# A change to a kernel

A Trainium2 kernel in raw Bass. Each change is traced through the code before it is run; then its result is given, and at the end why.

## The inputs

From the reference program:

~~~python
kernel_name = 'mk_conv_preact_d2_conv_nchw256_75f7cd'
~~~

The reference program's inputs, by name, type and shape:

~~~text
x: float32 [4, 256, 64, 64]
L0_conv_Wq: float32 [32, 256]
L0_conv_bq: float32 [32]
L0_conv_Wk: float32 [32, 256]
L0_conv_bk: float32 [32]
L0_conv_Wv: float32 [256, 256]
L0_conv_bv: float32 [256]
L0_conv_gamma: float32 [1]
L1_conv_w1: float32 [32, 256]
L1_conv_b1: float32 [32]
L1_conv_g1: float32 [32]
L1_conv_be1: float32 [32]
L1_conv_m1: float32 [32]
L1_conv_v1: float32 [32]
L1_conv_w2: float32 [256, 528]
L1_conv_b2: float32 [256]
L1_conv_g2: float32 [256]
L1_conv_be2: float32 [256]
L1_conv_m2: float32 [256]
L1_conv_v2: float32 [256]
~~~

## The kernel

This version passes the check below. Parts that the changes do not touch are left out, as marked.

~~~python
from contextlib import ExitStack
import concourse.bass as bass
from concourse import mybir
B, C, HW = 4, 256, 4096
CK = C // 8
MID = 32
PAIRS = MID * (MID + 1) // 2
P = 128
CH = 512
NCH = HW // CH
NT = HW // P
QT = CH // P
H2 = C // P
# ... lines 14 to 20 left out
F16_TOP = 2.0 ** 15
QK_TOP = 2.0 ** 14
M_ROWS = (2.0 ** 14, 2.0 ** 3)
LO = 2.0 ** 11
EXP_SHIFT = 8.0
SLOTS = 3
LEAD = 5
GRING = 10
RING = 4
# ... lines 30 to 36 stand in the diff
    ALU = mybir.AluOpType
    AX = mybir.AxisListType.X
    ctx = ExitStack()
    with ctx:
        def sb(name, shape, dt):
            return ctx.enter_context(nc.sbuf_tensor(name, shape, dt))
        def sem(name):
            return ctx.enter_context(nc.semaphore(name))
        xb = [sb(f"xb{i}", [P, H2, HW], f32) for i in range(2)]
# ... lines 46 to 59 left out
        nm = sb("nm", [P, QT], f32)
        mw = sb("mw", [P, 5, QT], f32)
        r1 = sb("r1", [P, QT], f32)
        r2 = sb("r2", [P, QT], f32)
        r3 = sb("r3", [P, QT], f32)
        mrow = sb("mrow", [P, QT, P], f16)
        rinv = sb("rinv", [P, QT], f32)
        ot = sb("ot", [P, QT, C], f32)
# ... lines 68 to 80 left out
        turned = nc.dram_tensor("turned", (2, 2 * MID, CH), f32)
        over_l = htl[:].rearrange("p t c -> p (t c)").bitcast(f32)
        over_h = hth[:].rearrange("p t c -> p (t c)")
        yb = [yb0[:], over_l[:, 0:CH]]
        qh = [qh0[:], over_h[:, 0:5 * CH].rearrange("p (g n) -> p g n", g=5)]
        ql = [ql0[:], over_h[:, 5 * CH:9 * CH].rearrange("p (g n) -> p g n", g=4)]
        yst = [over_h[:, (9 + i) * CH:(10 + i) * CH] for i in range(2)]
# ... lines 88 to 95 left out
        vs = sb("vs", [P, V_N], f32)
# ... lines 97 to 117 left out
        acc = [ctx.enter_context(nc.psum_tensor(f"acc{i}", [P, CH], f32)) for i in range(QT)]
# ... lines 119 to 134 left out
        xh_ok, xn_ok, xl_ok = sem("xh_ok"), sem("xn_ok"), sem("xl_ok")
# ... lines 136 to 162 left out
        sel_in, sel_mm, yh_ok, yl_ok = sem("sel_in"), sem("sel_mm"), sem("yh_ok"), sem("yl_ok")
# ... lines 164 to 172 left out
        LASTB = B - 1
        SHARED = NCH * LASTB
# ... lines 175 to 182 left out
        for b_ in range(B):
            for j_ in range(NCH):
                if b_:
                    JOBS.extend(("second", b_ - 1, c) for c in NORMED[j_])
# ... lines 187 to 192 left out
        JOBS.extend(("second", LASTB, c) for c in range(NCH))
        JOB = {job: i for i, job in enumerate(JOBS)}
        def slot_of(job):
# ... lines 196 to 198 left out
            if kind == "second" and b < LASTB:
# ... lines 200 to 203 left out
        SHARED_OUT = [("second", LASTB, c) for c in range(2, NCH)]
# ... lines 205 to 216 left out
        def set_of(n):
            return 0 if n < SHARED else (n - SHARED) % 2
        def halves_set(n):
            return 1 if n == SHARED - 1 else set_of(n)
# ... lines 221 to 236 left out
        def key_tile(g):
            at = g // QT % GRING * CH + g % QT * P
            return slice(at, at + P)
        def z_half(n, h):
            if n >= SHARED:
                return zt[set_of(n)][:, h]
# ... lines 243 to 253 left out
        EARLY = [(t, c) for c in range(NCH) for t in range(QT)] + [(QT, c) for c in range(NCH)]
        AHEAD = len(EARLY)
        ALL = B * NT * NCH
        def value_bank(f):
            return acc[(f + 1) % QT] if 0 < f < 2 * NCH - 1 else tps[0]
        def h_bank(c, k):
            return acc[2 * (c % 2) + k]
# ... lines 261 to 267 left out
        def _(sp):
# ... lines 269 to 280 left out
            def spread(c):
                par, at = c % 2, slice(c * CH, (c + 1) * CH)
                sp.wait_ge(qk_hi, c + 1)
                sp.dma_start(fst[0:64, 0, at], qkh[par][0:64]).then_inc(fg_in[par], 16)
# ... lines 285 to 287 left out
                sp.dma_start(fst[64:96, 0, at], qkl[par][0:32]).then_inc(fg_in[par], 16)
                sp.dma_start(gst[32:64, keys_at(c)], qkl[par][64:96]).then_inc(fg_in[par], 16)
            def spread_two(b, c):
                sp.wait_ge(qk_hi, qk_made(b, c))
                for e in range(2):
                    at, to = slice((c + e) * CH, (c + e + 1) * CH), keys_at(b * NCH + c + e)
                    q, k = slice(64 * e, 64 * e + 32), slice(64 * e + 32, 64 * e + 64)
                    sp.dma_start(fst[0:32, b % 2, at], qkh0[q]).then_inc(fg_in[0], 16)
                    sp.dma_start(fst[32:64, b % 2, at], qkh0[q]).then_inc(fg_in[0], 16)
# ... lines 297 to 300 left out
                    sp.dma_start(fst[64:96, b % 2, at], qkl0[q]).then_inc(fg_in[0], 16)
                    sp.dma_start(gst[32:64, to], qkl0[k]).then_inc(fg_in[0], 16)
            def rotate(n):
# ... lines 304 to 309 left out
                for i in ((0, 1) if n % 2 else (1,)):
                    sp.dma_start(yb0[2 * MID * i:2 * MID * (i + 1)], turned[n % 2]).then_inc(rot_in, 16)
                first = n % 2 * 2 * MID * CH
# ... lines 313 to 317 left out
            def store(n, h):
# ... lines 319 to 323 left out
                sp.dma_start(ov[b, :, h, c * CH:(c + 1) * CH],
                             z_half(n, h)).then_inc(og_free if n < SHARED else og_last[set_of(n)], 16)
            for dst, src in ((vs[:], vec), (wqn, wq), (wkn, wk), (idn[:], ident), (gm[:], gmean)):
# ... lines 327 to 340 left out
            for b in range(B):
                passing = iter([use for use in THROUGH if use[1] == b + 1])
                for J in range(NCH):
# ... lines 344 to 365 left out
                    if b == LASTB and J == 1:
                        sp.wait_ge(p_free, LASTB * STEPS + 1)
                        sp.dma_start(selh, sel).then_inc(sel_in, 16)
# ... lines 369 to 378 left out
        def _(dve):
# ... lines 380 to 384 left out
            def vc(k, n=1, p=P):
                return vs[0:p, k:k + n]
# ... lines 387 to 405 left out
            def magnitude(o, v, least, step=s):
                step(V.scalar_tensor_tensor(o, v, -1.0, v, ALU.mult, ALU.max))
                step(V.tensor_scalar(o, o, least, None, ALU.add))
            def moments(layer, n):
# ... lines 410 to 419 left out
                V.tensor_tensor(gin[layer][:, :, 1], bag[layer][:, :, 1], gmq[layer][:], ALU.add).then_inc(gn_in, 1)
# ... lines 421 to 424 left out
            def variance(layer, par):
# ... lines 426 to 430 left out
                g(V.tensor_tensor(gv[:], gs[:, :, 1], gq[:], ALU.subtract))
                V.tensor_scalar(gv[:], gv[:], 0.0, GN_EPS, ALU.max, ALU.add).then_inc(gn_var, 1)
# ... lines 433 to 440 left out
            s(V.tensor_reduce(col(K_NQ), wqn, AX, ALU.add, apply_absolute_value=True))
            s(V.tensor_reduce(col(K_NK), wkn, AX, ALU.add, apply_absolute_value=True))
            magnitude(col(K_U, 2), vc(V_BQ, 2), TINY)
            s(V.tensor_tensor(col(K_NQ, 2), col(K_NQ, 2), col(K_U, 2), ALU.add))
# ... lines 445 to 453 left out
            s(V.tensor_reduce(col(K_RV, 2), wvn, AX, ALU.add, apply_absolute_value=True))
# ... lines 455 to 461 left out
            over_stats(V.tensor_scalar(col(K_RV, 2), col(K_RV, 2), TINY, GN_MAX / F16_TOP, ALU.add, ALU.mult))
# ... lines 463 to 465 left out
            over_stats(V.tensor_tensor(bqk[keys, :], vs[keys, V_BK:V_BK + 1], sc[keys, K_BB:K_BB + 1], ALU.mult))
# ... lines 467 to 471 left out
            over_stats(V.tensor_scalar(mw[:, 4], mw[:, 0], 0.0, col(K_C2), ALU.mult, ALU.add))
# ... lines 473 to 477 left out
            V.tensor_tensor(wqkT[:, 1], acc[0][:, 0:256].rearrange("p (h c) -> p h c", h=2), wqkT[:, 0], ALU.subtract)
            dve.wait_ge(set_act, 2)
            V.tensor_tensor(wvT[:, 1], acc[2][:].rearrange("p (h c) -> p h c", h=2), wvT[:, 0],
                            ALU.subtract).then_inc(set_dve, 1)
# ... lines 482 to 486 left out
            def second_weights():
                dve.wait_ge(w1_in, 32)
                s(V.tensor_scalar(col(K_W), vc(V_V1), BN_EPS, None, ALU.add))
                yield
                s(V.tensor_scalar(col(K_W + 1, 2), vc(V_V2, 2), BN_EPS, None, ALU.add))
# ... lines 492 to 496 left out
                s(V.tensor_scalar(col(K_MX, 2), col(K_MX, 2), TINY, 2.0 ** -14, ALU.add, ALU.mult))
# ... lines 498 to 503 left out
                s(V.tensor_reduce(col(K_RS1), w1n, AX, ALU.add, apply_absolute_value=True))
# ... lines 505 to 509 left out
                s(V.tensor_scalar(col(K_RS1), col(K_RS1), TINY, 2.0 ** -7, ALU.add, ALU.mult))
# ... lines 511 to 516 left out
                s(V.tensor_tensor(col(K_T1), vc(V_B1), vc(V_M1), ALU.subtract))
                s(V.scalar_tensor_tensor(col(K_T1), col(K_T1), col(K_INV1), vc(V_BE1), ALU.mult, ALU.add))
# ... lines 519 to 522 left out
                V.tensor_tensor(w1T[:, 1], tps[1][:, 0:256].rearrange("p (h c) -> p h c", h=2), w1T[:, 0], ALU.subtract)
                s(V.tensor_tensor(w2r[32:64, :], tps[1][32:64, C:2 * C], w2r[32:64, :], ALU.subtract))
# ... lines 525 to 531 left out
                s(V.tensor_tensor(w2T[:, 1, 0:2], tps[1][:].rearrange("p (g c) -> p g c", g=2), w2T[:, 0, 0:2],
                                  ALU.subtract))
                mark["part1"] = s.n
                yield
                s(V.tensor_tensor(col(K_YB), col(K_YB), col(K_U), ALU.add))
# ... lines 537 to 541 left out
                s(V.tensor_tensor(w2T[:, 1, 2:4], tps[1][:].rearrange("p (g c) -> p g c", g=2), w2T[:, 0, 2:4],
                                  ALU.subtract))
                mark["weights"] = s.n
                yield
                s(V.tensor_tensor(col(K_INV2, 2), vc(V_G2, 2), col(K_W + 1, 2), ALU.mult))
                s(V.tensor_tensor(t2[:], vc(V_B2, 2), vc(V_M2, 2), ALU.subtract))
                yield
                s(V.tensor_tensor(t2[:], t2[:], col(K_INV2, 2), ALU.mult))
                s(V.tensor_tensor(t2[:], t2[:], vc(V_BE2, 2), ALU.add))
# ... lines 551 to 559 left out
                s(V.tensor_scalar(col(K_AA), col(K_AA), LO ** 0.5, None, ALU.mult))
                yield
                s(V.tensor_tensor(col(K_T), col(K_AA), col(K_AA), ALU.mult))
                s(V.reciprocal(col(K_IA), col(K_T)))
                yield
                s(V.tensor_scalar(sc2[:], col(K_INV2, 2), col(K_IA), LO, ALU.mult, ALU.mult))
                s(V.tensor_tensor(col(K_T), col(K_INV1), col(K_RS1), ALU.mult))
                yield
                s(V.tensor_tensor(s1a[:], col(K_T), col(K_AA), ALU.mult))
                s(V.tensor_tensor(t1a[:], col(K_T1), col(K_AA), ALU.mult))
                mark["scales"] = s.n
# ... lines 571 to 577 stand in the diff
                if kind == "first" or kind != "second" and job not in VISIT:
                    dve.wait_ge(x_in[b % 2][c], 16 * (b // 2 + 1))
                if job in VISIT:
                    dve.wait_ge(xt_in, 16 * (VISIT[job] + 1))
                if k >= 2:
                    dve.wait_ge(xl_ok, k - 1)
                for h in range(1 if job in SHARED_OUT else H2):
                    src = xt[:, h] if job in VISIT else xb[b % 2][:, h, c * CH:(c + 1) * CH]
                    last = V.tensor_scalar(xn[:, k % 2, h], src, rstd[layer][:, h:h + 1], nbias[layer][:, h:h + 1],
                                           ALU.mult, ALU.add)
                last.then_inc(xn_ok, 1)
            def qk_low(b, c, bank):
# ... lines 590 to 593 left out
                V.scalar_tensor_tensor(qkl[par], bank[:], (bqk2 if b else bqk)[:], qkh[par], ALU.add,
                                       ALU.subtract).then_inc(qk_lo, 1)
            def value_low(b, f, t, bank):
                dve.wait_ge(h_hi, 2 * b * NCH + f + 1)
                V.tensor_tensor(htl[:, t:t + 2], bank[:].rearrange("p (t c) -> p t c", t=2), hth[:, t:t + 2, 0:C],
                                ALU.subtract).then_inc(h_lo, 1)
# ... lines 600 to 602 left out
            def step_piece(u):
                if u + AHEAD < ALL:
                    piece_max((u + AHEAD) // NCH % NT, u % NCH, 0)
            def tile_max(G):
                if G:
                    dve.wait_ge(m_rows, G)
                for par in range(2):
                    dve.wait_ge(t_free[par], filled[par])
                carry_wait()
                t = G % NCH * QT
                V.tensor_reduce(nm[:], mx[:, t:t + QT], AX, ALU.max, negate=True).then_inc(nm_ok, 1)
            def low_part(u):
# ... lines 615 to 622 stand in the diff
                        dve.wait_ge(p_free, (G + 1) * NT)
                    V.reciprocal(rinv[:, j:j + 1], acc[j][:, C:C + 1]).then_inc(rinv_ok, 1)
                    if j >= 2:
                        dve.wait_ge(rinv_ok, G * QT + j + 1)
                        V.tensor_scalar(ot[:, j], acc[j][:, 0:C], rinv[:, j:j + 1], None,
                                        ALU.mult).then_inc(ot_dve, 1)
            def finish(G, h, par):
                b, J = divmod(G, NCH)
                full(par)
                dve.wait_ge(bv_ok, G + 1)
                at = slice(J * CH, (J + 1) * CH)
                V.scalar_tensor_tensor(xb[b % 2][:, h, at], tps[par][:], vout[:, h:h + 1], xb[b % 2][:, h, at],
                                       ALU.mult, ALU.add).then_inc(t_free[par], 1)
# ... lines 636 to 645 left out
                        dve.wait_ge(xt_in, 16 * (VISIT[use] + 1))
                    else:
                        dve.wait_ge(x_in[b % 2][c], 16)
                src = xt[:, h] if use in VISIT else xb[b % 2][:, h, c * CH:(c + 1) * CH]
                ins = V.bn_stats(bst[0][:, h, c], src)
                if h == H2 - 1:
                    ins.then_inc(xt_free, 1)
            def product(n, grp):
                rows = rows_of(grp)
# ... lines 655 to 665 stand in the diff
                if grp < 4:
                    if grp == 0 and before(n) is not None:
                        dve.wait_ge(z_mm, 2 * (before(n) + 1))
                    V.scalar_tensor_tensor(ql[k][:, grp], qh[k][:, grp], -LO, product_at(n, grp), ALU.mult,
                                           ALU.add).then_inc(ql_ok, 1)
                else:
                    V.scalar_tensor_tensor(qh[k][64:96, 4], qh[k][64:96, 4], -LO, product_at(n, 4)[64:96, :],
                                           ALU.mult,
                                           ALU.add).then_inc(ql_ok, 1)
            def project():
                early = iter([(t, c, i % 2) for i, (t, c) in enumerate(EARLY)])
                made = 0
                for part in ORDER:
# ... lines 679 to 688 left out
                    if part[0] == "v":
                        c, k = part[1:]
                        value_low(0, 2 * c + k, c * QT + 2 * k, h_bank(c, k))
                    if part[0] == "max":
                        for _ in range(part[1]):
                            piece_max(*next(early))
                            made += 1
                            if made == QT * NCH:
                                tile_max(0)
# ... lines 698 to 704 stand in the diff
                        normed(("v", b, VORD[RING + f // 2]))
                    if f == 2:
                        finish(G - 1, 0, 1)
                    if f == 4:
                        finish(G - 1, 1, 1)
                    if f in (5, 6):
                        second_stats(G - 1, f - 5, 1)
                    if f == 9:
                        moments(1, b - 1)
# ... lines 714 to 716 left out
                        variance(1, 1)
                    if f == 15:
                        bias(second_norm(b - 1), 1)
            def attend(b):
                if b == 0:
                    low_part(0)
                for J in range(NCH):
                    G = b * NCH + J
                    n = (b - 1) * NCH + J
# ... lines 726 to 737 stand in the diff
                            next(weights)
                        if b and n >= 1 and t in (3, 4, 7, 10, 12):
                            product_low(n - 1, (3, 4, 7, 10, 12).index(t))
                        if J and t in (5, 8):
                            finish(G - 1, (t - 5) // 3, 1)
                        if J and t in (6, 9):
                            second_stats(G - 1, (t - 6) // 3, 1)
                        if b and t in (13, 18)[:len(NORMED[J])]:
                            if J == 0 and t == 13:
                                dve.wait_ge(gn_ok, second_norm(b - 1) + 1)
                            normed(("second", b - 1, NORMED[J][(13, 18).index(t)]))
# ... lines 749 to 752 left out
                        if b < LASTB and J in STATS:
                            for i, at in enumerate(STATS[J]):
                                if t in (at, at + 1):
                                    next_stats(b + 1, 3 * J + i, t - at)
# ... lines 757 to 764 left out
                                dve.wait_ge(gn_ok, first_norm(b + 1) + 1)
                        if b < LASTB and 2 <= J <= 5 and t == 27:
                            normed(("qk", b + 1, 2 * (J - 2)))
                        if b < LASTB and J == NCH - 1 and t in (13, 16, 19, 22):
                            normed(("v", b + 1, VORD[(13, 16, 19, 22).index(t)]))
            project()
            weights = second_weights()
            attend(0)
            for b in range(1, B):
# ... lines 774 to 780 stand in the diff
                second_stats(LG, h, h)
            moments(1, LASTB)
            product_low(SHARED - 1, 0)
            variance(1, 0)
            for grp in range(1, 3):
                product_low(SHARED - 1, grp)
            bias(second_norm(LASTB), 1)
            dve.wait_ge(gn_ok, second_norm(LASTB) + 1)
            normed(("second", LASTB, 0))
# ... lines 790 to 796 stand in the diff
            normed(("second", LASTB, 2))
# ... lines 798 to 805 stand in the diff
                product(n + 1, 0)
                if c + 3 < NCH:
                    normed(("second", LASTB, c + 3))
# ... lines 809 to 816 stand in the diff
            V.tensor_tensor(o, o, xb[LASTB % 2][:, 1, HW - CH:HW], ALU.add).then_inc(res_dve, 1)
        @block.gpsimd
        def _(pool):
            tt = nc.gpsimd.tensor_tensor
            nc.gpsimd.memset(exps[:, 0:3], -0.5)
            nc.gpsimd.memset(exps[:, 3:4], 0.5)
            nc.gpsimd.memset(mrow[:], 0.0)
            nc.gpsimd.memset(hth[:, :, C:C + 1], 1.0)
            for i in range(2):
                nc.gpsimd.memset(mw[:, i], M_ROWS[i])
                nc.gpsimd.memset(mw[:, 2 + i], 1 / M_ROWS[i])
            nc.gpsimd.memset(ones, 1.0).then_inc(set_pool, 1)
            pool.wait_ge(set_pool, 1)
            pool.wait_ge(set_dve, mark["ratio"])
            tt(sc[:, K_A:K_A + 1], sc[:, K_T:K_T + 1], exps[:, 3:4], ALU.pow).then_inc(set_pool, 1)
# ... lines 832 to 837 stand in the diff
                if job in BY_ACT:
                    pool.wait_ge(xa_ok, BY_ACT.index(job) + 1)
                else:
# ... lines 841 to 846 stand in the diff
            def value_bias(b, J):
                pool.wait_ge(x_in[b % 2][J], 16 * (b // 2 + 1))
                if (b, J) == (0, 0):
                    pool.wait_ge(set_dve, mark["gbv"])
                if b and J == 0:
                    made = "v", b, VORD[NCH - 1]
                    pool.wait_ge(xh_ok, JOB[made] + 1)
                    pool.wait_ge(xn_ok, BY_DVE[made])
                at = slice(J * CH, (J + 1) * CH)
                for h in range(H2):
                    last = nc.gpsimd.tensor_scalar(xb[b % 2][:, h, at], xb[b % 2][:, h, at], 1.0, gbv[:, h:h + 1],
                                                   ALU.mult, ALU.add)
                last.then_inc(bv_ok, 1)
            step = Steps(pool, m_pool)
            def split_max(n):
# ... lines 862 to 864 left out
                step(tt(r3[:], nm[:], mw[:, 4], ALU.add))
                step(tt(mrow[:, :, 96], r3[:], mw[:, 2], ALU.mult))
                step(tt(r2[:], mrow[:, :, 96], mw[:, 0], ALU.mult))
                step(tt(r1[:], r3[:], r2[:], ALU.subtract))
                tt(mrow[:, :, 97], r1[:], mw[:, 3], ALU.mult).then_inc(m_rows, 1)
            def product(n, grp):
                rows = rows_of(grp)
                pool.wait_ge(rot_in, turns_made(n))
                tt(rt0[0:rows, grp], rt0[0:rows, grp], yb0[0:rows, :], ALU.mult).then_inc(pb_ok, 1)
            def residual(n, h):
# ... lines 875 to 877 left out
                tt(o, o, xb[b % 2][:, h, c * CH:(c + 1) * CH], ALU.add).then_inc(res_ok, 1)
# ... lines 879 to 882 left out
            for b in range(B):
# ... lines 884 to 887 left out
                for J in range(NCH):
# ... lines 889 to 891 left out
                    if (b, J) == (0, 1):
                        pool.wait_ge(set_dve, mark["variances"])
                        tt(sc[:, K_W:K_W + 3], sc[:, K_W:K_W + 3], exps[:, 0:3], ALU.pow).then_inc(set_pool, 1)
                    value_bias(b, J)
                    if (b, J) == (0, 2):
                        pool.wait_ge(set_dve, mark["square"])
                        tt(sc[:, K_AA:K_AA + 1], sc[:, K_A2:K_A2 + 1], exps[:, 3:4], ALU.pow).then_inc(set_pool, 1)
                    if b:
                        for c in NORMED[J]:
                            low(("second", b - 1, c))
# ... lines 902 to 921 left out
            power(second_norm(LASTB), 1)
            for c in range(2):
                low(("second", LASTB, c))
            for n in (SHARED - 2, SHARED - 1):
                for h in range(H2):
                    residual(n, h)
                if n == SHARED - 2:
                    low(("second", LASTB, 2))
# ... lines 930 to 935 stand in the diff
        def _(act):
            A = nc.scalar.activation
            act.wait_ge(set_pool, 1)
            act.wait_ge(set_dve, mark["zeros"])
            act.wait_ge(w_in, 16 * NLOADS)
            A(fst[96:P, 0], gst[96:P, 0:HW], ACT.Identity, bias=vs[96:P, V_FROW:V_FROW + 1]).then_inc(fc_ok, 1)
            act.wait_ge(set_pe, 2)
            A(wqkT[:, 0], acc[0][:, 0:256].rearrange("p (h c) -> p h c", h=2), ACT.Copy).then_inc(set_act, 1)
            act.wait_ge(wv_in, 16)
            act.wait_ge(set_dve, mark["over_v"])
            for h in range(H2):
                last = A(wvn[:, h], wvn[:, h], ACT.Copy, scale=sc[:, K_RW + h:K_RW + h + 1])
            last.then_inc(wv_ok, 1)
            act.wait_ge(set_pe, 3)
            A(wvT[:, 0], acc[2][:].rearrange("p (h c) -> p h c", h=2), ACT.Copy).then_inc(set_act, 1)
            def second_weights(part):
                act.wait_ge(set_pe, 4 + part)
                if part == 0:
                    A(w1T[:, 0], tps[1][:, 0:256].rearrange("p (h c) -> p h c", h=2), ACT.Copy)
                    A(w2r[:], tps[1][0:96, C:2 * C], ACT.Copy).then_inc(set_act, 1)
                else:
                    A(w2T[:, 0, 2 * part - 2:2 * part], tps[1][:].rearrange("p (g c) -> p g c", g=2),
                      ACT.Copy).then_inc(set_act, 1)
            def high(job):
                kind, b, c = job
                layer, k = int(kind == "second"), JOB[job]
                if c == 0:
                    act.wait_ge(gn_ok, (second_norm(b) if layer else first_norm(b)) + 1)
                if kind == "first" or kind != "second" and job not in VISIT:
                    act.wait_ge(x_in[b % 2][c], 16 * (b // 2 + 1))
                if job in VISIT:
                    act.wait_ge(xt_in, 16 * (VISIT[job] + 1))
                if LAST_THERE[job]:
                    kind0, b0, c0 = LAST_THERE[job]
                    if kind0 == "qk":
                        act.wait_ge(qk_mm, qk_made(b0, c0))
                    elif kind0 == "second":
                        act.wait_ge(y_mm, y_made(b0 * NCH + c0))
                    else:
                        act.wait_ge(h_mm, 2 * (b0 * NCH + (c0 if kind0 == "first" else VORD.index(c0)) + 1))
                for h in range(H2):
                    src = xt[:, h] if job in VISIT else xb[b % 2][:, h, c * CH:(c + 1) * CH]
                    last = A(xh[:, slot_of(job), h], src, ACT.Identity, bias=nbias[layer][:, h:h + 1],
                             scale=rstd[layer][:, h:h + 1])
                last.then_inc(xh_ok, 1)
                if job in BY_ACT:
                    act.wait_ge(xl_ok, k - 1)
                    for h in range(H2):
                        last = A(xn[:, k % 2, h], xb[0][:, h, c * CH:(c + 1) * CH], ACT.Identity,
                                 bias=nbias[0][:, h:h + 1], scale=rstd[0][:, h:h + 1])
                    last.then_inc(xa_ok, 1)
            def second_half(job):
# ... lines 988 to 990 left out
                A(xn[:, k % 2, 1], xb[b % 2][:, 1, c * CH:(c + 1) * CH], ACT.Identity, bias=nbias[1][:, 1:2],
                  scale=rstd[1][:, 1:2]).then_inc(xa_ok, 1)
            def qk_high(b, c, bank):
# ... lines 994 to 997 left out
                A(qkh[par], bank[:], ACT.Identity, bias=(bqk2 if b else bqk)[:]).then_inc(qk_hi, 1)
            def value_high(b, f, t, bank):
                act.wait_ge(h_mm, 2 * b * NCH + f + 1)
                A(hth[:, t:t + 2, 0:C], bank[:].rearrange("p (t c) -> p t c", t=2), ACT.Copy).then_inc(h_hi, 1)
            def row_copy(G, bank):
                act.wait_ge(m_mm, G + 1)
                A(gst[96:98, keys_at(G)], bank[96:98, :], ACT.Copy).then_inc(m_ok, 1)
            def powers(u):
# ... lines 1006 to 1008 left out
                A(ph[:, u % SLOTS], sps[u % 2][:], ACT.Exp, scale=esc[:]).then_inc(ph_ok, 1)
                A(p32[:, u % SLOTS], sps[u % 2][:], ACT.Exp, scale=esc[:]).then_inc(p32_ok, 1)
            def divide(G):
                for j in (0, 1):
                    act.wait_ge(rinv_ok, G * QT + j + 1)
                    A(ot[:, j], acc[j][:, 0:C], ACT.Copy, scale=rinv[:, j:j + 1]).then_inc(ot_act, 1)
            def y_out(n, bank):
                act.wait_ge(y_mm, y_made(n))
                last = n - 1 if n <= SHARED else n - 2
                if 0 <= last and n != SHARED + 1:
                    act.wait_ge(qh_ok, 5 * (last + 1))
# ... lines 1020 to 1026 stand in the diff
                    act.wait_ge(pb_ok, 5 * n + grp + 1)
                else:
                    act.wait_ge(pb_dve, 5 * (n - SHARED) + grp + 1)
                if grp == 0 and before(n) is not None:
                    act.wait_ge(z_mm, 2 * (before(n) + 1))
                if n == SHARED - 1 and grp == 0:
                    act.wait_ge(p_free, B * STEPS)
                A(qh[k][0:rows, grp], product_at(n, grp), ACT.Copy, scale=1.0 / LO).then_inc(qh_ok, 1)
            def z_out(n, h, bank):
                act.wait_ge(z_mm, 2 * n + h + 1)
                if n >= SHARED + 2:
                    act.wait_ge(og_last[set_of(n)], 32 * ((n - SHARED) // 2))
                elif 0 < 2 * n + h <= 2 * SHARED - 4:
                    act.wait_ge(og_free, 16 * (2 * n + h))
                A(z_half(n, h), bank[:], ACT.Relu, bias=t2[:, h:h + 1], scale=sc2[:, h:h + 1]).then_inc(z_ok, 1)
            def project():
                for part in ORDER:
                    if part[0] == "x":
                        high(("first", 0, part[1]))
                    if part[0] == "qk":
                        qk_high(0, part[1], sps[part[1] % 2])
                    if part[0] == "v":
                        c, k = part[1:]
                        value_high(0, 2 * c + k, c * QT + 2 * k, h_bank(c, k))
                    if part[0] == "rows":
                        row_copy(0, sps[0])
            def values(b):
                G = b * NCH
                divide(G - 1)
                if b >= 2:
                    z_out((b - 1) * NCH - 2, 1, tps[1])
                for f in range(2 * NCH):
                    value_high(b, f, VORD[f // 2] * QT + f % 2 * 2, value_bank(f))
                    if f in (1, 3, 5, 7):
                        high(("v", b, VORD[RING + f // 2]))
# ... lines 1062 to 1065 left out
            def attend(b):
                for J in range(NCH):
                    G, n = b * NCH + J, (b - 1) * NCH + J
                    nxt = b < LASTB and 3 <= J <= 6
                    for t in range(NT):
# ... lines 1071 to 1074 left out
                        if b == 0 and (J, t) == (2, 13):
                            act.wait_ge(set_act, 5)
                            A(w2T[:, 2], w2T[:, 0], ACT.Copy, scale=1.0 / LO)
                        if b == 0 and (J, t) == (2, 15):
                            A(w2r[64:96, :], w2r[64:96, :], ACT.Copy, scale=1.0 / LO).then_inc(set_act, 1)
                        if J and t == 1:
                            divide(G - 1)
                        if b and J and n >= 2 and t == 2:
                            z_out(n - 2, 1, tps[1])
                        if b and n >= 1 and t in (3, 4, 6, 7, 8):
                            product_high(n - 1, (3, 4, 6, 7, 8).index(t))
                        if b and t in (12, 17)[:len(NORMED[J])]:
                            high(("second", b - 1, NORMED[J][(12, 17).index(t)]))
                        if nxt and t == 14:
                            high(("qk", b + 1, 2 * (J - 3) + 1))
                        if b and 1 <= n < SHARED - 1 and t == 16:
                            z_out(n - 1, 0, tps[1])
# ... lines 1092 to 1095 left out
                        if b < LASTB and 2 <= J <= 5 and t == 27:
                            high(("qk", b + 1, 2 * (J - 2)))
                        if G + 1 < B * NCH and t == 28:
                            row_copy(G + 1, tps[1])
                        if b < LASTB and J == NCH - 1 and t in (12, 15, 18, 21):
                            high(("v", b + 1, VORD[(12, 15, 18, 21).index(t)]))
# ... lines 1102 to 1104 left out
            act.wait_ge(set_dve, mark["scales"])
            for b in range(1, B):
                values(b)
                attend(b)
            divide(B * NCH - 1)
            for grp in range(5):
                product_high(SHARED - 1, grp)
            for h in range(H2):
                z_out(SHARED - 2, h, acc[h])
# ... lines 1114 to 1127 stand in the diff
            for c in range(NCH):
                n = SHARED + c
                if c + 3 < NCH:
                    high(("second", LASTB, c + 3))
                if c + 1 < NCH:
                    product_high(n + 1, 0)
                    product_high(n + 1, 1)
                if c + 2 < NCH:
                    y_out(n + 2, tps[0])
                    halves_high(n + 2)
                if c + 1 < NCH:
                    for grp in range(2, 5):
                        product_high(n + 1, grp)
                        if grp == 2 and c + 3 < NCH:
                            second_half(("second", LASTB, c + 3))
                for h in range(H2):
                    z_out(n, h, acc[2 * (c % 2) + h])
        @block.tensor
        def _(pe):
# ... lines 1147 to 1153 left out
            for i in range(H2):
                last = tr(acc[0][:, i * P:(i + 1) * P], wqn[:, i * P:(i + 1) * P], idn[:])
            last.then_inc(set_pe, 1)
            pe.wait_ge(wv_ok, 1)
            for i in range(H2):
                at = slice(i * P, (i + 1) * P)
                for o in range(H2):
                    last = tr(acc[2][:, i * C + o * P:i * C + (o + 1) * P], wvn[:, o, at], idn[:])
# ... lines 1162 to 1207 left out
            def step_piece(u):
                if u + AHEAD < ALL:
                    g, c = divmod(u + AHEAD, NCH)
                    b, tile = divmod(g, NT)
                    if b and tile == 0:
                        pe.wait_ge(fg_in[0], spreads(b, c))
                    piece(b, tile, c, 0)
# ... lines 1215 to 1220 left out
            def rows(G, bank):
                pe.wait_ge(m_rows, G + 1)
                for q in range(QT):
                    last = mm(bank[:, q * P:(q + 1) * P], mrow[:, q], idh[:], start=True, stop=True)
                last.then_inc(m_mm, 1)
            def transposed(G, h, par):
# ... lines 1227 to 1229 left out
                for j in range(QT):
                    last = tr(tps[par][:, j * P:(j + 1) * P], ot[:, j, h * P:(h + 1) * P], idn[:])
                fill(last, par)
            def project_y(n, i, bank):
                slot = slot_of(("second", n // NCH, n % NCH))
                for w in range(2):
                    mm(bank[:], w1T[:, w, i], xh[:, slot, i], start=(i == 0 and w == 0), stop=False)
                if i == H2 - 1:
                    pe.wait_ge(xl_ok, JOB["second", n // NCH, n % NCH] + 1)
# ... lines 1239 to 1241 left out
            def project_two(n, bank):
                jobs = [("second", n // NCH, n % NCH + e) for e in range(2)]
                pe.wait_ge(xl_ok, max(JOB[job] for job in jobs) + 1)
                for i in range(H2):
                    for w, v in ((0, xh), (0, xl), (1, xh)):
                        for e, job in enumerate(jobs):
                            last = mm(bank[2 * MID * e:2 * MID * (e + 1)], w1T[:, w, i, 0:2 * MID],
# ... lines 1249 to 1262 left out
            def turned_channels(n, grp):
                i = 5 * (n - SHARED) + grp
                if grp == 0:
                    pe.wait_ge(yl_ok, n - SHARED + 1)
# ... lines 1267 to 1269 left out
                mm(turn_bank(n, grp)[0:rows_, :], selh[:, grp * P:grp * P + rows_], yst[set_of(n)], start=True,
                   stop=True).then_inc(sel_mm, 1)
            def project():
                early = iter([(t, c, i % 2) for i, (t, c) in enumerate(EARLY)])
                for part in ORDER:
# ... lines 1275 to 1283 left out
                    if part[0] == "max":
                        for _ in range(part[1]):
# ... lines 1286 to 1288 left out
                            if (tile, c) == (QT, 0):
# ... lines 1290 to 1300 left out
            def second_weights(part):
                pe.wait_ge(set_dve, mark[("scaled", "part0", "part1")[part]])
                for i in range(H2):
                    at = slice(i * P, (i + 1) * P)
                    if part == 0:
                        tr(tps[1][:, at], w1n[:, at], idn[:])
# ... lines 1307 to 1316 left out
            def values(b):
# ... lines 1318 to 1321 left out
                for f in range(2 * NCH):
                    if 1 <= f <= QT:
                        pe.wait_ge(ot_dve if f < 3 else ot_act, 2 * G - f % 2)
                    elif f == 2 * NCH - 1:
                        pe.wait_ge(h_lo, 2 * G + 1)
                    elif f:
# ... lines 1328 to 1337 left out
            def attend(b):
                for J in range(NCH):
                    G, n = b * NCH + J, (b - 1) * NCH + J
                    nxt = b < LASTB and 3 <= J <= 6
                    for t in range(NT):
# ... lines 1343 to 1354 left out
                        if t == NT - 1:
                            pe.wait_ge(pl_ok, u + 1)
                            for j in range(QT):
                                if j == 1:
                                    step_piece(u)
                                w = ph[:, u % SLOTS, j * P:(j + 1) * P]
                                mm(acc[j][:, 0:C + 1], w, hth[:, t], start=False, stop=False)
                                mm(acc[j][:, 0:C], w, htl[:, t], start=False, stop=False)
                                last = mm(acc[j][:, 0:C + 1], pl[:, u % SLOTS, j * P:(j + 1) * P], hth[:, t],
                                          start=False, stop=True)
# ... lines 1365 to 1370 stand in the diff
                                if t == 0 and J == 0 and b:
                                    pe.wait_ge(h_lo, 2 * G + 12 + j)
                                w = ph[:, u % SLOTS, j * P:(j + 1) * P]
                                mm(acc[j][:, 0:C + 1], w, hth[:, t], start=(t == 0), stop=False)
# ... lines 1375 to 1381 stand in the diff
                                          start=False, stop=False)
                        last.then_inc(p_free, 1)
                        if b == 0 and (J, t) in ((1, 18), (1, 21), (2, 9)):
                            free(1)
                            second_weights(((1, 18), (1, 21), (2, 9)).index((J, t)))
                        if b == 0 and (J, t) == (2, 13):
                            pe.wait_ge(set_dve, mark["weights"])
                            mm(tps[1][:, 8:9], ones[0:MID, :], sc[0:MID, K_YB:K_YB + 1], start=True,
# ... lines 1390 to 1442 left out
            for grp in range(5):
                pairs(SHARED - 2, 0, grp, acc[0])
            pairs(SHARED - 2, 1, 0, acc[1])
            moments(second_norm(LASTB), 1, 0)
            for grp in range(1, 5):
                pairs(SHARED - 2, 1, grp, acc[1])
            def first_convolution(c):
                pe.wait_ge(xh_ok, JOB["second", LASTB, c] + 1)
# ... lines 1451 to 1455 left out
            for grp in range(3):
                both_halves(SHARED - 1, grp, acc[2:4])
# ... lines 1458 to 1461 left out
            for grp in range(3, 5):
                both_halves(SHARED - 1, grp, acc[2:4])
# ... lines 1464 to 1467 left out
            for n in (SHARED, SHARED + 1):
                pe.wait_ge(z_ok, 2 * (SHARED - 1))
                both_halves(SHARED, n - SHARED, acc[0:2])
                turned_channels(*((SHARED, 4), (SHARED + 1, 0))[n - SHARED])
            for c in range(NCH):
                n = SHARED + c
                banks = acc[2 * (c % 2):2 * (c % 2) + 2]
# ... lines 1475 to 1490 left out
def kernel(x, L0_conv_Wq, L0_conv_bq, L0_conv_Wk, L0_conv_bk, L0_conv_Wv, L0_conv_bv, L0_conv_gamma,
# ... lines 1492 to 1497 left out
    base = [sum(MID - e for e in range(d)) for d in range(MID + 1)]
    def column(i, c):
        lo, hi = sorted((c, (c + i) % MID))
        return base[hi - lo] + lo
    order = [column(i, c) for i in range(MID // 2) for c in range(MID)]
    rest = [column(MID // 2, c) for c in range(REM)]
    w2p = np.zeros((C, W2C), f)
    w2p[:, :4 * P] = np.asarray(L1_conv_w2)[:, order]
    for r in range(3):
        at = 4 * P + r * 32
        w2p[:, at:at + REM] = np.asarray(L1_conv_w2)[:, rest]
# ... lines 1509 to 1520 stand in the diff
        vec[:, k] = np.tile(np.asarray(v), 4)
    vec[:, V_GAMMA] = np.asarray(L0_conv_gamma)[0]
    for k, v in ((V_B1, L1_conv_b1), (V_G1, L1_conv_g1), (V_BE1, L1_conv_be1), (V_M1, L1_conv_m1),
                 (V_V1, L1_conv_v1)):
        vec[:, k] = np.tile(np.asarray(v), 4)
    for k, v in ((V_BV, L0_conv_bv), (V_B2, L1_conv_b2), (V_G2, L1_conv_g2), (V_BE2, L1_conv_be2),
# ... lines 1527 to 1532 stand in the diff
        "wk": np.tile(np.asarray(L0_conv_Wk), (4, 1)),
        "wv": np.ascontiguousarray(np.asarray(L0_conv_Wv).reshape(H2, P, C).transpose(1, 0, 2)),
        "w1": np.tile(np.asarray(L1_conv_w1), (4, 1)),
        "w2": np.ascontiguousarray(w2p.reshape(H2, P, W2C).transpose(1, 0, 2)),
        "vec": vec,
        "ident": np.eye(P, dtype=f),
        "gmean": np.kron(np.eye(P // GROUP, dtype=f), np.full((GROUP, GROUP), 1 / GROUP, f)),
        "sel": sel,
    }
# ... lines 1542 to 1548 left out
~~~

## The check

Each version is built for the chip and then run in the instruction-level simulator with its race detector on. The run must end, and the outputs must be finite and agree with the reference within bounds. A version can fail by a data race, a semaphore race, a deadlock, NaN or inf, wrong values, a read of memory that it has not written, or a refusal by the build. The simulator fills memory that was never written with NaN and refuses most reads of bytes that still belong to an earlier tile. The race detector takes semaphore waits and drains, with what follows from them, as order. Queue order serves between TensorE's matmuls and transposes, except in the row-tile case below; on another engine it does not order a compute instruction's write after an earlier compute instruction's read, whatever the distance. It also counts as data races, when nothing orders them, two engines on one PSUM bank and 32-partition quadrant, reads included; two matmuls from different row tiles of one tiling mode into one bank and quadrant; and two Pool instructions in which different Q7 cores both read or both write the same 16 partitions, the cores being counted from each operand's start partition. A wait on an engine's compute instruction covers its earlier compute instructions. Most reads of SBUF or PSUM bytes last written under another tensor's name are refused, padding included.

## Change 1, to the kernel above

~~~diff
--- before.py
+++ after.py
@@ -30,7 +30,7 @@
 STEPS = NCH * NT
 TURNS = MID // 2
 V_BQ, V_BK, V_BV, V_GAMMA, V_B1, V_G1, V_BE1, V_M1, V_V1 = 0, 1, 2, 4, 5, 6, 7, 8, 9
-V_B2, V_G2, V_BE2, V_M2, V_V2, V_FROW, V_N = 10, 12, 14, 16, 18, 20, 21
+V_B2, V_G2, V_BE2, V_M2, V_V2, V_FROW, V_LOW, V_N = 10, 12, 14, 16, 18, 20, 21, 22
 def build(nc, x, wq, wk, wv, w1, w2, vec, ident, gmean, sel, out):
     f32, f16 = mybir.dt.float32, mybir.dt.float16
     ACT = mybir.ActivationFunctionType
@@ -571,7 +571,7 @@
                 yield
             SECOND = [(0, t) for t in (13, 14, 17, 19, 20, 23, 25, 27, 28)]
             SECOND += [(1, t) for t in (10, 13, 14, 17, 18, 19, 20, 21, 22, 23, 25, 27)]
-            SECOND += [(2, t) for t in (10, 13, 14, 16)] + [(3, t) for t in (10, 16, 18, 19)]
+            SECOND += [(2, t) for t in (10, 13, 14, 16)] + [(J, 11) for J in (3, 4, 5, 6)]
             def normed(job):
                 kind, b, c = job
                 layer, k = int(kind == "second"), JOB[job]
@@ -615,8 +615,8 @@
                 dve.wait_ge(p32_ok, u + 1)
                 V.tensor_tensor(pl[:, u % SLOTS], p32[:, u % SLOTS], ph[:, u % SLOTS],
                                 ALU.subtract).then_inc(pl_ok, 1)
-            def divide(G):
-                for j in range(QT):
+            def divide(G, some):
+                for j in some:
                     if j + 1 < QT:
                         dve.wait_ge(acc_mm, G * (QT - 1) + j + 1)
                     else:
@@ -655,11 +655,6 @@
                 dve.wait_ge(sel_mm, 5 * (n - SHARED) + grp + 1)
                 V.tensor_tensor(product_at(n, grp), yb[set_of(n)][0:rows, :], product_at(n, grp),
                                 ALU.mult).then_inc(pb_dve, 1)
-            def halves_low(n):
-                k = set_of(n)
-                dve.wait_ge(yh_ok, n - SHARED + 1)
-                V.scalar_tensor_tensor(yst[k][32:64], yst[k][32:64], -LO, yb[k][32:64, :], ALU.mult,
-                                       ALU.add).then_inc(yl_ok, 1)
             def product_low(n, grp):
                 k = halves_set(n)
                 dve.wait_ge(qh_ok, 5 * n + grp + 1)
@@ -698,7 +693,7 @@
             def values(b):
                 G = b * NCH
                 step_piece(G * NT - 1)
-                divide(G - 1)
+                divide(G - 1, range(QT))
                 for f in range(2 * NCH):
                     value_low(b, f, VORD[f // 2] * QT + f % 2 * 2, value_bank(f))
                     if f in (1, 3, 5, 7):
@@ -726,12 +721,14 @@
                     nxt = b < LASTB and 3 <= J <= 6
                     for t in range(NT):
                         u = G * NT + t
+                        if t == 0 and J:
+                            divide(G - 1, (0,))
                         if u and (t or J):
                             step_piece(u - 1)
                         if t == 24 and G + 1 < B * NCH:
                             tile_max(G + 1)
                         if t == 0 and J:
-                            divide(G - 1)
+                            divide(G - 1, range(1, QT))
                         if t + 1 < NT or J + 1 < NCH:
                             low_part(u + 1)
                         if b == 0 and (J, t) in SECOND:
@@ -774,7 +771,7 @@
                 values(b)
                 attend(b)
             LG = B * NCH - 1
-            divide(LG)
+            divide(LG, range(QT))
             for h in range(H2):
                 finish(LG, h, h)
             for h in range(H2):
@@ -790,7 +787,9 @@
             for grp in range(3, 5):
                 product_low(SHARED - 1, grp)
             normed(("second", LASTB, 1))
-            halves_low(SHARED)
+            k = set_of(SHARED)
+            dve.wait_ge(yh_ok, 1)
+            V.tensor_tensor(yst[k], yb[k], yst[k], ALU.subtract).then_inc(yl_ok, 1)
             product(SHARED, 0)
             product(SHARED, 1)
             product_low(SHARED, 0)
@@ -798,8 +797,6 @@
             for grp in range(2, 5):
                 product(SHARED, grp)
                 product_low(SHARED, grp - 1)
-                if grp == 3:
-                    halves_low(SHARED + 1)
             product_low(SHARED, 4)
             for c in range(NCH - 1):
                 n = SHARED + c
@@ -809,8 +806,6 @@
                 for grp in range(1, 5):
                     product(n + 1, grp)
                     product_low(n + 1, grp - 1)
-                    if grp == 3 and c + 2 < NCH:
-                        halves_low(n + 2)
                 product_low(n + 1, 4)
             dve.wait_ge(z_ok, 2 * B * NCH)
             o = z_half(B * NCH - 1, 1)
@@ -832,6 +827,10 @@
             def power(k, layer):
                 pool.wait_ge(gn_var, k + 1)
                 tt(rstd[layer][:], gve[layer][:], exps[:, 0:2], ALU.pow).then_inc(gn_pow, 1)
+            def halves_low(n):
+                k = set_of(n)
+                pool.wait_ge(yh_ok, n - SHARED + 1)
+                tt(yst[k], yb[k], yst[k], ALU.subtract).then_inc(yl_ok, 1)
             def low(job):
                 k = JOB[job]
                 pool.wait_ge(xh_ok, k + 1)
@@ -841,6 +840,7 @@
                     pool.wait_ge(xn_ok, BY_DVE[job])
                 for h in range(H2):
                     if h and job in SHARED_OUT:
+                        halves_low(SHARED + job[2] - 1)
                         pool.wait_ge(xa_ok, len(BY_ACT) + SHARED_OUT.index(job) + 1)
                     last = tt(xl[:, slot_of(job), h], xn[:, k % 2, h], xh[:, slot_of(job), h], ALU.subtract)
                 last.then_inc(xl_ok, 1)
@@ -930,6 +930,8 @@
             for c in range(NCH):
                 if c + 3 < NCH:
                     low(("second", LASTB, c + 3))
+                elif c + 2 < NCH:
+                    halves_low(SHARED + c + 2)
                 for h in range(H2 if c + 1 < NCH else 1):
                     residual(SHARED + c, h)
         @block.scalar
@@ -1020,7 +1022,8 @@
                 A(yb[set_of(n)], bank[:], ACT.Relu, bias=t1a[:], scale=s1a[:]).then_inc(y_ok, 1)
             def halves_high(n):
                 act.wait_ge(y_ok, y_made(n))
-                A(yst[set_of(n)], yb[set_of(n)], ACT.Copy, scale=1.0 / LO).then_inc(yh_ok, 1)
+                A(yst[set_of(n)], yb[set_of(n)], ACT.Copy,
+                  scale=vs[:, V_LOW:V_LOW + 1]).then_inc(yh_ok, 1)
             def product_high(n, grp):
                 k, rows = halves_set(n), rows_of(grp)
                 if n < SHARED:
@@ -1114,14 +1117,14 @@
                 high(("second", LASTB, h))
             y_out(SHARED, tps[0])
             halves_high(SHARED)
-            for h in range(H2):
-                z_out(SHARED - 1, h, acc[2 + h])
+            high(("second", LASTB, 2))
+            z_out(SHARED - 1, 0, acc[2])
             product_high(SHARED, 0)
-            high(("second", LASTB, 2))
             product_high(SHARED, 1)
             y_out(SHARED + 1, tps[0])
             halves_high(SHARED + 1)
             product_high(SHARED, 2)
+            z_out(SHARED - 1, 1, acc[3])
             second_half(("second", LASTB, 2))
             for grp in range(3, 5):
                 product_high(SHARED, grp)
@@ -1365,6 +1368,8 @@
                                 if j + 1 < QT:
                                     last.then_inc(acc_mm, 1)
                         else:
+                            if t == 0 and J and b == 0:
+                                step_piece(u)
                             for j in range(QT):
                                 if t == 0 and J:
                                     pe.wait_ge(ot_act if j < 2 else ot_dve, 2 * G - 1 + j % 2)
@@ -1375,7 +1380,8 @@
                                 mm(acc[j][:, 0:C], w, htl[:, t], start=False, stop=False)
                             if t == 0 and J == 0 and b:
                                 pe.wait_ge(h_lo, 2 * (G + NCH))
-                            step_piece(u)
+                            if t or J == 0 or b:
+                                step_piece(u)
                             pe.wait_ge(pl_ok, u + 1)
                             for j in range(QT):
                                 last = mm(acc[j][:, 0:C + 1], pl[:, u % SLOTS, j * P:(j + 1) * P], hth[:, t],
@@ -1509,12 +1515,12 @@
     sel = np.zeros((P, W2C), np.float16)
     for i in range(MID // 2):
         for c in range(MID):
-            sel[(c + i) % MID, i * MID + c] = LO
+            sel[(c + i) % MID, i * MID + c] = 1
             sel[MID + (c + i) % MID, i * MID + c] = 1
     for r in range(3):
         for c in range(MID):
             at = 4 * P + r * MID + c
-            sel[(c + MID // 2) % MID, at] = LO
+            sel[(c + MID // 2) % MID, at] = 1
             sel[MID + (c + MID // 2) % MID, at] = 1
     vec = np.zeros((P, V_N), f)
     for k, v in ((V_BQ, L0_conv_bq), (V_BK, L0_conv_bk)):
@@ -1527,6 +1533,7 @@
                  (V_M2, L1_conv_m2), (V_V2, L1_conv_v2)):
         vec[:, k:k + 2] = np.asarray(v).reshape(2, P).T
     vec[96:98, V_FROW] = M_ROWS
+    vec[MID:, V_LOW] = 1
     arrays = {
         "x": np.ascontiguousarray(np.asarray(x).reshape(B, C, HW)),
         "wq": np.tile(np.asarray(L0_conv_Wq), (4, 1)),
~~~

### Trace

1. Hunks in order.
 - V_LOW = 21, V_N = 22: `vec` and `vs` gain one column.
 - SECOND: the last four `next(weights)` move from (3; 10, 16, 18, 19) to (3..6, 11).
 - `divide(G, some)`: the groups are chosen; touches `rinv`, `ot`, acc, `acc_mm`, `rinv_ok`.
 - DVE `halves_low` is removed; one full-height subtract remains for SHARED (`yst`, `yb`, `yh_ok`, `yl_ok`).
 - DVE `attend`: `divide(G - 1, (0,))` goes ahead of `step_piece(u - 1)`, the rest after it.
 - Pool gains `halves_low`, called inside `low` and in the last loop.
 - ACT `halves_high` scales by `vs[:, 21]`; `high(2)` moves up; `z_out(SHARED - 1, 1, acc[3])` moves down.
 - PE: for b = 0, J > 0, t = 0, `step_piece(u)` precedes the acc loop.
 - Host: `sel` LO becomes 1; `vec[MID:, V_LOW] = 1`.

2. Column. V_V2 = 18 takes 18 and 19, V_FROW takes 20, so 21 is free. `vec = np.zeros((P, V_N), f)`, then rows 32..127 get 1. ACT has already waited `w_in` before the `vs[96:P, V_FROW...]` read. A per-partition fp32 scale on a Copy is already used as `scale=rinv[:, j:j + 1]`. Legal and written.

3. Arithmetic. ACT gives `yst` rows 0..31 = 0·y = 0 and rows 32..127 = f16(y). `yb - yst` then gives rows 0..31 = f16(y) and rows 32..63 = f16(y − f16(y)). `sel` has 1 in row (c+i)%32 and in 32 + that row, so the matmul sums high and low. Rows 64..127 of `sel` stay 0, and `yst` is finite there because ACT writes all rows. Does f16(y) overflow now that y is not divided by LO? Pair i = 0 is y_c·y_c, and `qh` stores it in f16 after 1/LO, so for the finite passing values y² ≤ 65504·2048, or y ≤ 11583. That fits. The residue is at most a few units.

4. Bytes and dtypes. `yst` is f16 [P, 512], `yb` is f32 [P, 512]; both start at partition 0. The Pool's `low` likewise subtracts `xh` from `xn`. No PSUM operand is given to Pool. `yst[i]` occupies columns (9+i)·512 of `over_h`, beyond qh (0..4) and ql (5..8). Full-height writes touch no bytes that ACT was not already writing.

5. Coverage of `halves_low`. DVE does n = SHARED. SHARED_OUT jobs are c = 2..7, and `halves_low(SHARED + job[2] - 1)` gives SHARED+1..SHARED+6. In the Pool loop c = 5 fails `c + 3 < NCH` but meets `c + 2 < NCH`, giving SHARED+7; c = 6 does neither. Eight increments of `yl_ok`, each n once.

6. Two engines now raise `yl_ok`. Can Pool's increment meet PE's wait for 1? Pool waits `yh_ok` ≥ 2 for SHARED+1. ACT raises that after `product_high(SHARED, 0)`, which waits `pb_dve` ≥ 1. DVE raises that in `product(SHARED, 0)` after waiting `sel_mm` ≥ 1, which PE raises after `yl_ok` ≥ 1. At that time only the DVE increment exists. The order is therefore forced: no semaphore race.

7. Rewrites of `yst[k]` and `yb[k]`. ACT's `y_out(n+2)` follows `product_high(n, 4)`, which waits `pb_dve` of group 4, hence DVE's read of `yb`, `sel_mm`, PE's read of `yst`, and before that `yl_ok` from Pool. Pool's and DVE's reads of `yb` together are reads of SBUF only. Closed.

8. Can Pool block in a cycle? `low(2)` stops after h = 0 for `yh_ok` ≥ 2, then for `xa_ok` of `second_half(2)`. ACT issues `halves_high(SHARED + 1)` before that `second_half`, so `xl_ok` gains no later dependency. Before it, Pool needs residual(SHARED−2), whose z_out precedes on ACT.
 In the loop at c, `low(c+3)` needs residual(SHARED+c−1), whose z_out ends ACT's trip c−1, before `halves_high(SHARED+c+2)` in trip c. `high(c+3)` opens trip c. DVE's `normed(c+3)` follows `product(n+1, 0)`, which needs `yl_ok` for n+1, given in the preceding `low`; its own `xl_ok` wait is for job c+1, also earlier. At c = 0, `halves_low(SHARED+2)` needs residual(SHARED−1, 1), hence z_out on acc[3], which ACT does before the loop. At c = 5 the call follows residual(SHARED+4), z_out of trip 4. PE's loop lines are left out; the printed pre-loop pattern has turned(n+1, 0) after only part of n, and Pool needs z only through n−2 there, which PE has finished. No cycle shows.

9. Moved ACT work. z_out order is still (SHARED−1, 0), (SHARED−1, 1), SHARED, so `z_ok` counts keep their meaning. acc[3] is read later; PE's printed wait before `acc[0:2]` is `z_ok` ≥ 2·(SHARED−1), which needs nothing of SHARED−1. `product_high(SHARED, 0..2)` needs products that wait on `sel_mm` and `qh_ok`. The bank given by `turn_bank` and the later wait for acc[2:4] are left out. `high(2)` retains its LAST_THERE wait; which slot that is stays unseen.

10. DVE `divide` split. PE at t = 31 raises `acc_mm` after j = 0, then runs `step_piece(u)` at j = 1. DVE's j = 0 waits G·3+1, met before that piece; its `step_piece(u - 1)` then takes the piece; then j = 1, 2, 3. `rinv_ok` still rises in order 4G+1..4G+4. DVE reads acc[0] while PE writes acc[1]: different banks. The old `rinv[:, 0]` reader on ACT finished before PE could refill acc[0], through `ot_act`.

11. PE's early `step_piece`. For b = 0, J > 0, t = 0 the call precedes the `ot` waits; the complement `t or J == 0 or b` excludes exactly this case, so one call is made. Its bank is freed by DVE's previous piece_max, which runs before `divide(G - 1, range(1, QT))` and needs none of the acc refills. Fill order of that parity is unchanged. The `fg_in` wait needs tile 0 of b = 1, u+40 = 256..263, u = 216..223: not a t = 0 step.

12. SECOND counts: 9+12+4+4 = 29 as before. The printed tail segments are: the AA·LO^0.5 one, T/IA, sc2/T, s1a. The first moves only from t = 10 to 11 in J = 3, so Pool's `mark["square"]` wait, which must come no later than that segment, is barely affected. The others are DVE-only and end at (6, 11); ACT waits `mark["scales"]` before b = 1. `K_T` must survive from J = 5 to J = 6; no printed line there writes it, though some norm helpers are left out.

13. Weighing: no fault follows from printed lines. The riskiest new access is Pool's in-place subtract on `yst`, closed on entry by `pool.wait_ge(yh_ok, n - SHARED + 1)` and on reuse by the `yl_ok`, `sel_mm`, `pb_dve` chain. The remaining doubt is in the unseen slots and PE tail waits. Forecast: it passes.

Verdict before the run: it passes the check (chance of passing: 83 in 100).

### Result

The version passed the check. It also gave the right result on a Trainium2 chip.

## Why change 1 passed

A near version failed with a data race:

~~~text
RaceCondition: Serialization hazard (Pool instruction with Q7 core 2 reading SBUF partitions 32-47 then Pool instruction with Q7 core 0 reading SBUF partitions 32-47): the earlier instruction is Pool instruction #580 and engine Pool is only synchronized with Pool instructions through #577 when the current instruction issues; two Q7 cores both reading, or both writing, the same 16 SBUF partitions at the same time can corrupt data and hang the Pool engine (seen on trn2 hardware). Make the Pool engine wait for the earlier instruction's completion before it issues the current one.
Earlier instruction:
[cut]
~~~

From that version to this one:

~~~diff
--- before.py
+++ after.py
@@ -31,5 +31,5 @@
 TURNS = MID // 2
 V_BQ, V_BK, V_BV, V_GAMMA, V_B1, V_G1, V_BE1, V_M1, V_V1 = 0, 1, 2, 4, 5, 6, 7, 8, 9
-V_B2, V_G2, V_BE2, V_M2, V_V2, V_FROW, V_N = 10, 12, 14, 16, 18, 20, 21
+V_B2, V_G2, V_BE2, V_M2, V_V2, V_FROW, V_LOW, V_N = 10, 12, 14, 16, 18, 20, 21, 22
 def build(nc, x, wq, wk, wv, w1, w2, vec, ident, gmean, sel, out):
     f32, f16 = mybir.dt.float32, mybir.dt.float16
@@ -790,5 +790,5 @@
             k = set_of(SHARED)
             dve.wait_ge(yh_ok, 1)
-            V.tensor_tensor(yst[k][32:64], yb[k][32:64, :], yst[k][32:64], ALU.subtract).then_inc(yl_ok, 1)
+            V.tensor_tensor(yst[k], yb[k], yst[k], ALU.subtract).then_inc(yl_ok, 1)
             product(SHARED, 0)
             product(SHARED, 1)
@@ -831,5 +831,5 @@
                 k = set_of(n)
                 pool.wait_ge(yh_ok, n - SHARED + 1)
-                tt(yst[k][32:64], yb[k][32:64, :], yst[k][32:64], ALU.subtract).then_inc(yl_ok, 1)
+                tt(yst[k], yb[k], yst[k], ALU.subtract).then_inc(yl_ok, 1)
             def low(job):
                 k = JOB[job]
@@ -1023,5 +1023,6 @@
             def halves_high(n):
                 act.wait_ge(y_ok, y_made(n))
-                A(yst[set_of(n)], yb[set_of(n)], ACT.Copy).then_inc(yh_ok, 1)
+                A(yst[set_of(n)], yb[set_of(n)], ACT.Copy,
+                  scale=vs[:, V_LOW:V_LOW + 1]).then_inc(yh_ok, 1)
             def product_high(n, grp):
                 k, rows = halves_set(n), rows_of(grp)
@@ -1533,4 +1534,5 @@
         vec[:, k:k + 2] = np.asarray(v).reshape(2, P).T
     vec[96:98, V_FROW] = M_ROWS
+    vec[MID:, V_LOW] = 1
     arrays = {
         "x": np.ascontiguousarray(np.asarray(x).reshape(B, C, HW)),
~~~

The place most easily broken is Pool's new `halves_low`. The near version wrote `tt(yst[k][32:64], yb[k][32:64, :], yst[k][32:64], ALU.subtract)`. Cores count from the operand's start partition, so core 0 serves partitions 32-47 there. In a Pool instruction starting at partition 0, core 2 serves them. The message shows that pair: core 2 in Pool instruction #580, then core 0, with Pool synchronized only through #577. The message does not name the lines. The earlier one is likely a full-height `tt`, such as the h = 0 subtraction in `low` just before the call. `pool.wait_ge(yh_ok, n - SHARED + 1)` waits on ACT and gives no proof that #580 has finished. The rule comes from the check's text and the message.

This version writes `tt(yst[k], yb[k], yst[k], ALU.subtract)`. It starts at partition 0, so each core keeps the 16 partitions it has in the neighbouring full-height instructions.

Full height would have turned rows 0 to 31 into a residue too. The ACT copy with `scale=vs[:, V_LOW:V_LOW + 1]` prevents that: `vec[MID:, V_LOW] = 1` leaves 0 in those rows, so `yb - 0` stores f16(y). Rows 32 to 63 get the residue, and DVE's one subtract for SHARED takes the same form.

The trace in hindsight. The forecast was right, but the trace did not test the decisive rule. Step 4 notes "both start at partition 0" without using it for the Q7 cores, and step 13 closes the riskiest access with the `yh_ok` wait, which orders Pool after ACT but not after Pool's own preceding instruction. Steps 3, 5 and 6 hold on the values, the eight increments and the forced `yl_ok` order.

Step 3 rounds its bound "y ≤ 11583" up: 65504·2048 = 134152192, whose root is about 11582.4. The conclusion is unaffected.

Steps 8, 9, 10, 11 and 12 leaned partly on left-out lines: PE's tail, `turn_bank`, the slot of `high(2)`, the piece banks and the norm helpers. The pass settles those doubts for the simulator's schedule, and the chip gave the right result.

To carry over. When a subtract on a partition slice moves to Pool, count the Q7 cores from its start partition and compare them with the neighbouring Pool instructions on the same partitions. If it is widened to full height instead, check what the extra rows now hold.
